# Transformer block with sparse latent, windowed and dense attention and routed experts

A Trainium2 kernel in raw Bass, and a series of changes to it. Each change is traced through the code, then its result is given.

The kernel runs eight sequences of 256 tokens, two per trip, in four trips of a `Fori` on every engine. SP moves inputs, gathered scores and expert weights; PE writes matmuls and transposes into the eight banks of `ps`; DVE and ACT empty those banks into SBUF buffers such as `SAf`, `big`, `kto` and `wide`, which successive stages reuse; Pool splits the latent keys into three bf16 parts. Each trip goes through latent attention with selected keys, two windowed attention and feed-forward layers, a dense attention layer and routed experts, with layer normalisations along the way. Within a trip, order comes from semaphores raised by the producing instruction and from each engine's own queue. At the end of a trip every engine drains and raises `done`, after which Pool clears the pass semaphores and releases the others through `go`.

## The inputs

The reference program's inputs, by name, type and shape:

~~~text
L0_attn_x: float32 [8, 256, 128]
L0_attn_W_dkv: float32 [128, 32]
L0_attn_W_uk: float32 [32, 512]
L0_attn_W_uv: float32 [32, 512]
L0_attn_W_dq: float32 [128, 64]
L0_attn_W_uq: float32 [64, 512]
L0_attn_W_qr: float32 [64, 256]
L0_attn_W_kr: float32 [128, 32]
L0_attn_W_out: float32 [512, 128]
L0_attn_idx_wq: float32 [128, 256]
L0_attn_idx_wk: float32 [128, 64]
L0_attn_idx_w: float32 [4]
L0_attn_raw_delta: float32 [16]
L0_ffn_wqkv: float32 [2, 128, 1536]
L0_ffn_q_scale: float32 [2, 64]
L0_ffn_k_scale: float32 [2, 64]
L0_ffn_wo: float32 [2, 512, 128]
L0_ffn_ln_g: float32 [2, 128]
L0_ffn_ln_b: float32 [2, 128]
L0_ffn_w1: float32 [2, 128, 682]
L0_ffn_b1: float32 [2, 682]
L0_ffn_w2: float32 [2, 341, 128]
L0_ffn_b2: float32 [2, 128]
L0_c: float32 [8, 128]
L0_wmod: float32 [128, 768]
L1_attn_W_qkv: float32 [384, 128]
L1_attn_b_qkv: float32 [384]
L1_attn_W_out: float32 [128, 128]
L1_attn_b_out: float32 [128]
L1_ffn_gate_w: float32 [16, 128]
L1_ffn_expert_bias: float32 [16]
L1_ffn_w_gate: float32 [16, 128, 128]
L1_ffn_w_up: float32 [16, 128, 128]
L1_ffn_w_down: float32 [16, 128, 128]
L1_ffn_shared_gate_w: float32 [128, 128]
L1_ffn_shared_up_w: float32 [128, 128]
L1_ffn_shared_down_w: float32 [128, 128]
L1_c: float32 [8, 128]
L1_wmod: float32 [128, 768]
~~~

## The kernel

This version passes the check below. Parts that the changes do not touch are left out, as marked.

~~~python
import math
from contextlib import ExitStack
import numpy as np
import concourse.bass as bass
from concourse import mybir
F32 = mybir.dt.float32
BF16 = mybir.dt.bfloat16
U32 = mybir.dt.uint32
ALU = mybir.AluOpType
ACT = mybir.ActivationFunctionType
AX = mybir.AxisListType
P = 128
B, L, D = 8, 256, 128
NB = 2
PASSES = B // NB
NT = NB * L // P
W = NB * L
H, DH, DR, DC, DQ = 8, 64, 32, 32, 64
IH = 4
LW, RANKS = 64, 32
GT = L - LW
GP = 4
NG = GT // GP
GF = DC + 2 * DR
WIN = 64
HID = 341
SETUP = ("weights_loaded", "cols_set", "setup_exp", "c_act_ready", "delta_ready", "delta_sin", "mod_mm", "absorb_mm",
         "setup_done", "dve_setup_step", "act_setup_step")
HC = [128, 128, 85]
E1, TOPK = 16, 8
H1, D1 = 16, 8
WMAX = 192
EXCLUDED, FORWARD, TAKEN = -3.0e38, -1.0e30, -3.4e38
MASKED = -1.0e30
SCALE_A = float(DH + DR) ** -0.5
SCALE_1 = 1.0 / math.sqrt(D1)
ROUTE = 2.826
LN_AND_EXP = "natural_log_exp_and_others"
LN_SHIFT = 65536.0
def shape_constants():
    f = np.float32
    c = {}
    c["ident"] = np.eye(P, dtype=f)
    theta = (1.0 / np.float32(10000.0) ** (2.0 * np.arange(DR // 2, dtype=f) / DR)).astype(f)
    pos = np.arange(L)
    turned = np.where(pos < LW, pos, 2 * pos - (LW - 1))
    ang = np.stack([turned, pos, pos]).astype(f)[:, :, None] * theta
    ang = ang.reshape(3, 2, P, DR // 2).transpose(2, 0, 1, 3).reshape(P, 6, DR // 2).astype(np.float64)
    c["rope_cos"], c["rope_sin"] = np.cos(ang).astype(f), np.sin(ang).astype(f)
    rank = np.arange(LW, LW + RANKS).astype(f)[None, :] * np.tile(theta, 2)[:, None]
    rank = rank.astype(np.float64)
    one = np.ones((DC, RANKS))
    c["rank_a"] = np.concatenate([one, np.cos(rank), np.sin(rank)]).astype(f)
    c["rank_b"] = np.concatenate([one, -np.sin(rank), np.cos(rank)]).astype(f)
    half = np.arange(0, DH, 2, dtype=f)
    inv = (1.0 / np.float32(10000.0) ** (half / DH)).astype(f)
    fr = (np.arange(L, dtype=f)[:, None] * inv[None, :]).astype(np.float64)
    fr = np.concatenate([fr, fr], 1)
    base = ((half + 0.4 * DH) / (1.4 * DH)).astype(np.float64)
    power = (np.arange(L) - L // 2) / float(WIN // 2)
    sc = base[None, :] ** power[:, None]
    sc = np.concatenate([sc, sc], 1)
    sign = np.concatenate([-np.ones(DH // 2), np.ones(DH // 2)])
    x = np.stack([np.cos(fr) * sc, np.cos(fr) / sc, np.sin(fr) * sc * sign, np.sin(fr) / sc * sign], 1)
    c["xpos"] = x.reshape(2, P, 4 * DH).transpose(1, 0, 2).astype(f)
    i = np.arange(P)[:, None]
    j0, j1 = np.arange(P)[None, :], LW + np.arange(WMAX)[None, :]
    ok0 = np.where(i < LW, j0 < LW + RANKS, (j0 <= i) & (j0 > i - LW))
    ok1 = (j1 <= i + P) & (j1 > i + P - LW)
    c["mask_a"] = np.where(np.concatenate([ok0, ok1], 1), 0, MASKED).astype(f)
    ok0 = (j0 <= i) & (j0 >= i - WIN)
    ok1 = (j1 <= i + P) & (j1 >= i + P - WIN)
    c["mask_w"] = np.where(np.concatenate([ok0, ok1], 1), 0, MASKED).astype(f)
    s0, s1 = np.arange(LW + RANKS)[None, :], np.arange(WMAX)[None, :]
    m0 = np.where(s0 < LW, np.where(s0 <= i - LW, 0, EXCLUDED), np.where(s0 > i, FORWARD, EXCLUDED))
    m0[:LW] = 0
    m1 = np.where(s1 <= i + P - LW, 0, EXCLUDED)
    c["mask_i"] = np.concatenate([m0, m1], 1).astype(f)
    c["source"] = (np.arange(P)[:, None] + np.array([[0, P]])).astype(f)
    return c
class Steps:
    def __init__(self, eng, sem):
        self.eng, self.sem, self.n = eng, sem, 0
    def mark(self, ins):
        ins.then_inc(self.sem, 1)
        self.n += 1
        return self.n
    def wait(self, n=None):
        self.eng.wait_ge(self.sem, self.n if n is None else n)
    def link(self, ins):
        self.mark(ins)
        self.wait()
def program(nc, A, out, idx_scratch, score_scratch):
    ctx = ExitStack()
    with ctx:
        def sb(name, shape, dt=F32):
            return ctx.enter_context(nc.sbuf_tensor(name, shape, dt))
        done = ctx.enter_context(nc.semaphore("pass_done"))
        go = {n: ctx.enter_context(nc.semaphore("go_" + n)) for n in ("sp", "act", "dve", "pe")}
        sems = {}
        def sig(name):
            if name not in sems:
                sems[name] = ctx.enter_context(nc.semaphore(name))
            return sems[name]
        SAf = sb("SAf", [P, 4096])
        loads = []
        def weight(name, shape, src=None):
            t = sb("w_" + name, shape)
            loads.append((t[tuple(slice(None) for _ in shape)], A[name] if src is None else src))
            return t
# ... lines 111 to 149 left out
        xg = region[:, parts[3]:parts[4]].rearrange("p (i n) -> p i n", i=3)
        big = sb("big", [P, 2048])
        wmod = SAf[:, 0:12 * D].rearrange("p (l n) -> p l n", l=2)
        uqT = SAf[0:DH, 1536:2048].rearrange("p (h n) -> p h n", h=H)
# ... lines 154 to 156 left out
        xpos = SAf[:, 3584:4096].rearrange("p (t n) -> p t n", t=2)
        qk_scale = big[:, 0:512].rearrange("p (l n) -> p l n", l=2)
        rope_cos = big[:, 512:608].rearrange("p (i n) -> p i n", i=6)
        rope_sin = big[:, 608:704].rearrange("p (i n) -> p i n", i=6)
        rope_t = big[:, 704:896].rearrange("p (s i n) -> p s i n", s=2, i=6)
        for name, t in (("xpos", xpos), ("rope_cos", rope_cos), ("rope_sin", rope_sin), ("wmod", wmod), ("uqT", uqT), ("ukT", ukT), ("uvT", uvT), ("w_out0", w_out0)):
            loads.append((t, A[name]))
# ... lines 164 to 181 left out
        x_tok = sb("x_tok", [P, NT, D])
        y_tok = big[:, 0:W].rearrange("p (k n) -> p k n", k=NT)
        xT = sb("xT", [P, W])
        fT = sb("fT", [P, W])
        hT = sb("hT", [P, W])
        sh = sb("sh", [P, NB, L])
        mod = sb("mod", [P, 12, NB])
        cqT = sb("cqT", [DQ, W])
        kvsrc = sb("kvsrc", [P, NT, GF])
        ckv_b = sb("ckv_b", [P, NB, DC])
        ckv_c = sb("ckv_c", [LW, NB, DC])
        kr_abs = sb("kr_abs", [P, NT, DR])
        kr_raw = sb("kr_raw", [P, NT, DR])
        ka = sb("ka", [P, NT, 2, DC + DR])
        kaT = sb("kaT", [P, W])
        kv_part = [sb(n, [P, NT, GF], BF16) for n in ("kv_hi", "kv_mid", "kv_lo")]
        kv_rem = SAf[:, 0:2 * NT * GF].rearrange("p (s k n) -> p s k n", s=2, k=NT)
        xc, sq, rstd = big[:, 0:W], big[:, W:2 * W], big[:, 2 * W:3 * W]
        irel = big[:, 0:2 * IH * WMAX].rearrange("p (s h n) -> p s h n", s=2, h=IH)
        qa = sb("qa", [P, H, DC + DR])
        qb = sb("qb", [P, H, GF])
        qaT = sb("qaT", [P, 4, W])
        qbT = sb("qbT", [GF, NB, GT, H])
        iscore = sb("iscore", [P, NB, LW + RANKS + WMAX])
        top8 = sb("top8", [P, NT, RANKS])
        topi = sb("topi", [P, NT, RANKS], U32)
        topb = sb("topb", [P, NT, RANKS], BF16)
        kto = sb("kto", [P, 4096])
        q_abs, q_mu, q_c, q_s = (kto[:, 256 * i:256 * i + 256] for i in range(4))
        hot0 = kto[:, 0:3072].bitcast(BF16)
        oTa = kto[:, 3072:4096].rearrange("p (i n) -> p i n", i=2)
        kT = kto[:, 0:2048].rearrange("p (i n) -> p i n", i=4)
        oT = kto[:, 2048:4096].rearrange("p (i n) -> p i n", i=4)
        hot1 = big[:, 0:LW * RANKS // 2].bitcast(BF16)
        wide = sb("wide", [P, GT * RANKS])
        gath = wide[0:GF, :]
        idxb = wide[:, 3072:6144].bitcast(BF16)
        og = wide[0:DC, 0:GT * H].rearrange("p (t h) -> p t h", h=H)
        qiT = wide[:, 0:1024].rearrange("p (i n) -> p i n", i=2)
        kiT = wide[:, 1024:1536]
# ... lines 222 to 227 left out
        PT = sb("PT", [P, 4, 512])
        mx = sb("mx", [P, 16, H])
        nb = sb("nb", [P, 16, H])
        ls = sb("ls", [P, 16, H])
        rl = sb("rl", [P, 16, H])
        ssq = sb("ssq", [P, NT, 2 * H])
        rs = sb("rs", [P, NT, 2 * H])
        cqs = sb("cqs", [P, NT, H])
        rt = sb("rt", [P, 8, NT * E1])
        rsm = sb("rsm", [P, 4 * NT + 8 * NT])
        combT = sb("combT", [E1, W])
        ps = ctx.enter_context(nc.psum_tensor("ps", [P, 8, 512], F32))
        def pass_end(eng, name):
            eng.drain().then_inc(done, 1)
            eng.wait_ge(go[name], 1)
            eng.sem_clear(go[name])
        def cols(k):
            return slice(P * k, P * k + P)
        def bcols(b):
            return slice(L * b, L * b + L)
        def keys(T):
            return P if T == 0 else WMAX
        def key_cols(b, T):
            return slice(L * b, L * b + P) if T == 0 else slice(L * b + LW, L * b + L)
        def SA(T, width):
            return SAf[:, 2048 * T:2048 * T + H * width].rearrange("p (h n) -> p h n", h=H)
        def bc(ap, axis, n):
            v = ap.unsqueeze(axis)
            shape = list(v.shape)
            shape[axis] = n
            return v.broadcast_to(shape)
        SCORE_BANKS = {0: [(0, (0, 2, 4, 6)), (1, (1, 3, 5, 7))],
                       1: [(0, (0, 2)), (1, (1, 3)), (2, (4, 6)), (3, (5, 7))]}
        UNITS = {0: [(0, 0), (4, 0)], 1: [(0, 0), (0, 1), (4, 0), (4, 1)]}
        UNITS_BEFORE = [0, 2, 6, 8]
        block = ctx.enter_context(nc.Block())
        @block.sync
        def _(sp):
            for dst, src in loads:
                sp.dma_start(dst, src).then_inc(sig("weights_loaded"), 16)
            for dst, src in rows:
                n = dst.shape[-1] if len(dst.shape) == 2 else dst.shape[1] * dst.shape[2]
                flat = dst[:, :] if len(dst.shape) == 2 else dst[:, :, :].rearrange("p a n -> p (a n)")
                sp.dma_start(flat, src.to_broadcast([P, n])).then_inc(sig("weights_loaded"), 16)
            with sp.Fori(0, PASSES) as it:
                src = A["x"][bass.ds(NB * it, NB), :, :].rearrange("b (t p) d -> p (b t) d", p=P)
                sp.dma_start(x_tok[:, :, :], src).then_inc(sig("x_loaded"), 16)
                for b in range(NB):
                    sp.wait_ge(sig("top_ready"), 2 * b + 2)
                    first = LW * RANKS
                    sp.dma_start(idx_scratch[b, 0:first].rearrange("(p r) -> p r", r=RANKS),
                                 topb[LW:P, 2 * b, :]).then_inc(sig("idx_saved"), 16)
                    sp.dma_start(idx_scratch[b, first:].rearrange("(p r) -> p r", r=RANKS),
                                 topb[:, 2 * b + 1, :]).then_inc(sig("idx_saved"), 16)
                def spread(b):
                    sp.wait_ge(sig("idx_saved"), 32 * NB)
                    if b > 0:
                        sp.wait_ge(sig("gscore_mm"), 3 * b)
                        sp.wait_ge(sig("gathT_mm"), 3 * b)
                    sp.dma_start(idxb, idx_scratch[b:b + 1, :].to_broadcast([P, GT * RANKS]))\
                      .then_inc(sig("idx_spread"), 16)
                spread(0)
                for b in range(NB):
                    for n in range(3):
                        sp.wait_ge(sig("gsc_ready"), 3 * b + n + 1)
                        to = score_scratch[b, n, :].rearrange("(m q c) -> q m c", q=4, c=512)
                        sp.dma_start(to, gsc[:, n, :]).then_inc(sig("gsc_saved"), 16)
                    if b + 1 < NB:
                        spread(b + 1)
                    for n in range(3):
                        sp.wait_ge(sig("gsc_saved"), 48 * (b + 1))
                        T, p0 = (0, LW) if n == 0 else (1, LW * (n - 1))
                        if n == 0 and b > 0:
                            sp.wait_ge(sig("pt_mm"), 6 * b)
                            sp.wait_ge(sig("xg_loaded"), 192 * b)
                        dst = SA(T, keys(T) + RANKS)
                        for t in range(GP):
                            own = score_scratch[b, n, :].rearrange("(t h g u r) -> t u g h r", t=GP, h=H, g=16, u=GP)
                            sp.dma_start(dst[p0 + t:p0 + LW:GP, :, keys(T):], own[t, t])\
                              .then_inc(sig(f"gsc_back{T}"), 16)
                    for T in range(2):
                        sp.wait_ge(sig("att_prob"), 2 * b + T + 1)
                        for n in ([0] if T == 0 else [1, 2]):
                            p0 = LW if n == 0 else LW * (n - 1)
                            for t in range(GP):
                                sp.dma_start(xg[:, n, RANKS * t:RANKS * t + RANKS],
                                             SA(T, keys(T) + RANKS)[p0 + t:p0 + LW:GP, :, keys(T):])\
                                  .then_inc(sig("xg_loaded"), 16)
                sp.wait_ge(sig("a_out"), 2 * NB)
                for i in range(3):
                    sp.dma_start(experts[:, i, :, :], A["experts"][:, i, :, :]).then_inc(sig("experts_loaded"), 16)
                sp.wait_ge(sig("y_ready"), 1)
                dst = out[bass.ds(NB * it, NB), :, :].rearrange("b (t p) d -> p (b t) d", p=P)
                sp.dma_start(dst, y_tok[:, :, :]).then_inc(sig("y_stored"), 16)
                sp.wait_ge(sig("y_stored"), 16)
                pass_end(sp, "sp")
        @block.vector
        def _(dve):
            st = Steps(dve, sig("dve_setup_step"))
            dve.memset(mean_mat[:, :], 1.0 / P).then_inc(sig("cols_set"), 1)
            dve.memset(eps_col[:, :], 1e-5).then_inc(sig("cols_set"), 1)
            dve.memset(one_col[:, :], 1.0).then_inc(sig("cols_set"), 1)
            dve.memset(shift_col[:, :], 0.5 * math.log(LN_SHIFT)).then_inc(sig("cols_set"), 1)
            st.mark(dve.memset(sh[:, :, :], 0.0))
            dve.wait_ge(sig("weights_loaded"), 16 * (len(loads) + len(rows)))
# ... lines 333 to 380 left out
            with dve.Fori(0, PASSES) as it:
                st = Steps(dve, sig("dve_step"))
                st.link(dve.tensor_copy(mod[:, :, :], modT[:, :, bass.ds(NB * it, NB)]))
                def layernorm(n, src, modulate, nout):
                    dve.wait_ge(sig("ln_mean"), n + 1)
                    dve.tensor_tensor(xc, src, ps[:, 0, :], ALU.subtract).then_inc(sig("ln_centered"), 1)
                    dve.wait_ge(sig("ln_centered"), n + 1)
                    dve.wait_ge(sig("ln_rstd"), n + 1)
                    st.link(dve.tensor_tensor(xc, xc, rstd, ALU.mult))
                    modulate()
                def by_batch(c, s, dst):
                    def go_():
                        for b in range(NB):
                            dve.tensor_scalar(dst[:, bcols(b)], xc[:, bcols(b)], mod[:, c, b:b + 1], mod[:, s, b:b + 1],
                                              ALU.mult, ALU.add).then_inc(sig("ln_out"), 1)
                    return go_
# ... lines 397 to 403 left out
                def tile_scores(a, T, width, mask):
                    dve.wait_ge(sig("att_mm"), a + 1)
                    n, off = keys(T), P * T
                    for bank, heads in SCORE_BANKS[T]:
                        k = len(heads)
                        ins = dve.tensor_tensor(
                            SA(T, width)[:, heads[0]:heads[-1] + 1:2, 0:n],
                            ps[:, bank, 0:k * n].rearrange("p (h n) -> p h n", h=k),
                            bc(mask[:, off:off + n], 1, k), ALU.add)
                    ins.then_inc(sig("att_evac"), 1)
                    dve.wait_ge(sig("att_evac"), a + 1)
                def tile_norm(a, T, width):
                    dve.wait_ge(sig("att_exp"), a + 1)
                    st.link(dve.reciprocal(rl[:, a % 4, :], ls[:, a % 4, :]))
                    v = SA(T, width)[:, :, :]
                    dve.tensor_tensor(v, v, bc(rl[:, a % 4, :], 2, width), ALU.mult).then_inc(sig("att_prob"), 1)
                def tile_pt(a, T):
                    for u in range(len(UNITS[T])):
                        if u % 2:
                            dve.wait_ge(sig("pt_mm"), 12 * (a // 4) + UNITS_BEFORE[a % 4] + u + 1)
                            rows_ = P if UNITS[T][u][1] == 0 else LW
                            dve.tensor_copy(PT[0:rows_, u, :], ps[0:rows_, 4 + u % 3, :]).then_inc(sig("pt_dve"), 1)
# ... lines 426 to 468 left out
                for k in range(NT):
                    T = k % 2
                    raw = ps[:, 5 + k % 2, 0:H * DR]
                    dve.wait_ge(sig("q2_log"), k + 1)
                    st.link(dve.scalar_tensor_tensor(q_mu, raw, 0.0, q_abs, ALU.max, ALU.add))
                    if k > 0:
                        dve.wait_ge(sig("q_turned"), k)
                    for s, dsts in ((0, (qa[:, :, DC:],)), (1, (qb[:, :, DC:2 * DC], qb[:, :, 2 * DC:]))):
                        C, Sn = ropeC[:, 2 * s + T, :], ropeS[:, 2 * s + T, :]
                        st.mark(dve.tensor_tensor(v8(q_c), v8(q_mu), bc(C, 1, H), ALU.mult))
                        st.mark(dve.tensor_tensor(v8(q_s)[:, :, 0:16], v8(q_mu)[:, :, 16:32], bc(Sn[:, 0:16], 1, H), ALU.mult))
                        st.link(dve.tensor_tensor(v8(q_s)[:, :, 16:32], v8(q_mu)[:, :, 0:16], bc(Sn[:, 16:32], 1, H), ALU.mult))
                        for dst in dsts:
                            dve.tensor_tensor(dst, v8(q_c), v8(q_s), ALU.add).then_inc(sig("q_ready"), 1)
                        dve.wait_ge(sig("q_ready"), 3 * k + (1, 3)[s])
                    dve.wait_ge(sig("q_turned"), k + 1)
                    t0, t1, p0 = (0, LW, LW) if T == 0 else (LW, GT, 0)
                    for i in range(2):
                        src = ps[0:GF, 3 + i, :].rearrange("p (h t) -> p t h", h=4)[:, p0:P, :]
# ... lines 488 to 504 left out
                for b in range(NB):
# ... lines 506 to 511 left out
                    for T in range(2):
                        a = 2 * b + T
                        tile_scores(a, T, keys(T) + RANKS, mask_a)
                        dve.wait_ge(sig(f"gsc_back{T}"), 64 * (1 + T) * (b + 1))
                        tile_max(a, T, keys(T) + RANKS, None)
                    for T in range(2):
                        tile_norm(2 * b + T, T, keys(T) + RANKS)
                    for T in range(2):
                        tile_pt(2 * b + T, T)
                    dve.wait_ge(sig("a_out"), 2 * b + 2)
                    xb = xT[:, bcols(b)]
                    st.link(dve.scalar_tensor_tensor(xb, ps[:, 4, 0:L], mod[:, 2, b:b + 1], xb, ALU.mult, ALU.add))
                    xl = xT[:, L * b + LW:L * b + L]
                    dve.scalar_tensor_tensor(xl, ps[:, 5, 0:GT], mod[:, 2, b:b + 1], xl, ALU.mult, ALU.add)\
                       .then_inc(sig("x_updated"), 1)
                dve.wait_ge(sig("x_updated"), 2)
                layernorm(1, xT[:, :], by_batch(4, 3, fT), 4)
                dve.wait_ge(sig("ln_out"), 4)
                def shift(n):
                    v = fT[:, :].rearrange("p (b t) -> p b t", b=NB)
                    dve.tensor_copy(sh[0:64, :, :], v[0:64, :, :]).then_inc(sig("shifted"), 1)
                    dve.tensor_copy(sh[64:P, :, 1:L], v[64:P, :, 0:L - 1]).then_inc(sig("shifted"), 1)
                    dve.wait_ge(sig("shifted"), 2 * n + 2)
                for l in range(2):
                    shift(2 * l)
                    for k in range(NT):
                        T = k % 2
                        m = NT * l + k
                        dve.wait_ge(sig("qk_squared"), m + 1)
                        pb = 2 * (k % 2)
                        v3 = lambda ap: ap.rearrange("p (s h n) -> p s h n", s=2, h=H)
                        qk = ps[:, pb:pb + 2, :].rearrange("p s (h n) -> p s h n", h=H)
                        r0, r1 = v3(big[:, 0:1024]), v3(big[:, 1024:2048])
                        tab = xtab[:, l, T, :].rearrange("p (c s n) -> p c s n", c=2, s=2)
                        if m > 0:
                            dve.wait_ge(sig("qk_turned"), m)
                        hh_ = DH // 2
                        st.mark(dve.tensor_tensor(r0, qk, bc(tab[:, 0, :, :], 2, H), ALU.mult))
                        st.mark(dve.tensor_tensor(r1[:, :, :, 0:hh_], qk[:, :, :, hh_:], bc(tab[:, 1, :, 0:hh_], 2, H), ALU.mult))
                        st.link(dve.tensor_tensor(r1[:, :, :, hh_:], qk[:, :, :, 0:hh_], bc(tab[:, 1, :, hh_:], 2, H), ALU.mult))
                        st.mark(dve.tensor_tensor(big[:, 0:1024], big[:, 0:1024], big[:, 1024:2048], ALU.add))
                        st.link(dve.tensor_reduce(ssq[:, k, :], SAf[:, 1024 * (k % 2):1024 * (k % 2) + 1024]
                                                  .rearrange("p (h n) -> p h n", n=DH), AX.X, ALU.add))
                        dve.tensor_scalar(ssq[:, k, :], ssq[:, k, :], 1e-24, None, ALU.max).then_inc(sig("ssq_ready"), 1)
                        dve.wait_ge(sig("rs_ready"), m + 1)
                        nt = nb[:, 14:16, :].rearrange("p u h -> p (u h)")
                        st.link(dve.tensor_tensor(nt, ssq[:, k, :], rs[:, k, :], ALU.mult))
                        st.link(dve.scalar_tensor_tensor(nt, nt, -0.5, rs[:, k, :], ALU.mult, ALU.mult))
                        st.link(dve.scalar_tensor_tensor(rs[:, k, :], nt, 1.5, rs[:, k, :], ALU.add, ALU.mult))
                        st.mark(dve.tensor_scalar(cqs[:, k, :], rs[:, k, 0:H], 8.0, None, ALU.mult))
                        kk = big[:, 512:1024].rearrange("p (h n) -> p h n", h=H)
                        dve.tensor_tensor(kk, kk, bc(rs[:, k, H:], 2, DH), ALU.mult).then_inc(sig("qk_ready"), 1)
                        dve.wait_ge(sig("qk_turned"), m + 1)
                        dve.tensor_copy(kT[:, :, cols(k)], ps[:, 7, :].rearrange("p (i n) -> p i n", i=4))\
                           .then_inc(sig("k_copied"), 1)
                    for k in range(NT):
                        T, a = k % 2, 4 + 4 * l + k
                        if k >= 2:
# ... lines 570 to 580 left out
                    def affine():
                        dve.tensor_scalar(hT[:, :], xc, ln_gb[:, l, 0:1], ln_gb[:, l, 1:2], ALU.mult, ALU.add)\
                           .then_inc(sig("ln_out"), 1)
# ... lines 584 to 594 left out
                for b in range(NB):
                    dve.scalar_tensor_tensor(xT[:, bcols(b)], fT[:, bcols(b)], mod[:, 5, b:b + 1], xT[:, bcols(b)],
                                             ALU.mult, ALU.add).then_inc(sig("x_updated"), 1)
                dve.wait_ge(sig("x_updated"), 4)
                layernorm(4, xT[:, :], by_batch(7, 6, hT), 8)
                for m in range(4):
                    dve.wait_ge(sig("qk1_mm"), 2 * m + 2)
                    dve.tensor_scalar(kT[:, m, :], ps[:, 4 + m, :], b1k[:, m:m + 1], None, ALU.add).then_inc(sig("k1_copied"), 1)
                for u in range(2 * NT):
# ... lines 604 to 606 left out
                    st.link(dve.tensor_reduce(mx[:, u, :].rearrange("p (g j) -> p g j", j=2), sc, AX.X, ALU.max))
                    dve.tensor_scalar(nb[:, u, :], mx[:, u, :], -SCALE_1, None, ALU.mult).then_inc(sig("l1_bias"), 1)
                    def back(u):
                        k, half = u // 2, u % 2
# ... lines 611 to 617 left out
                        dve.tensor_tensor(att1[:, k, o].rearrange("p (j g n) -> p g j n", j=2, g=4),
                                          ps[:, 7, P * k + 64 * half:P * k + 64 * half + 64]
                                          .rearrange("p (j g n) -> p g j n", j=2, g=4),
                                          bc(rl[:, u, :].rearrange("p (g j) -> p g j", j=2), 3, D1), ALU.mult)\
                           .then_inc(sig("att1_ready"), 1)
                    if u > 0:
                        back(u - 1)
                back(u)
                dve.wait_ge(sig("l1_out"), 1)
                for b in range(NB):
                    st.link(dve.tensor_scalar(xc[:, bcols(b)], ps[:, 1, bcols(b)], b1o[:, 0:1], mod[:, 8, b:b + 1],
                                              ALU.add, ALU.mult))
                    dve.tensor_tensor(xT[:, bcols(b)], xT[:, bcols(b)], xc[:, bcols(b)], ALU.add).then_inc(sig("x_updated"), 1)
                dve.wait_ge(sig("x_updated"), 6)
                layernorm(5, xT[:, :], by_batch(10, 9, hT), 10)
                v4 = lambda ap: ap.rearrange("p (k e) -> p k e", e=E1)
# ... lines 634 to 663 left out
                for b in range(NB):
                    dve.scalar_tensor_tensor(xT[:, bcols(b)], ps[:, 6, bcols(b)], mod[:, 11, b:b + 1], xT[:, bcols(b)],
                                             ALU.mult, ALU.add).then_inc(sig("x_updated"), 1)
                pass_end(dve, "dve")
        @block.scalar
        def _(act):
# ... lines 670 to 673 left out
            act.activation(ang[:, 0, :], delta_row[:, :], ACT.Exp, scale=-1.0).then_inc(sig("setup_exp"), 1)
            act.activation(dcol[:, 0:1], delta_col[:, :], ACT.Exp, scale=-1.0).then_inc(sig("setup_exp"), 1)
            act.wait_ge(sig("delta_ready"), 2)
            for t in (ang, dcol[:, :].unsqueeze(2)):
                for i in range(2):
                    act.activation(t[:, 5 + i, :], t[:, 3 + i, :], ACT.Sin).then_inc(sig("delta_sin"), 1)
            act.wait_ge(sig("setup_done"), 1)
            with act.Fori(0, PASSES) as it:
                st = Steps(act, sig("act_step"))
                act.preload_act_table_set(LN_AND_EXP)
                act.wait_ge(sig("x_turned"), 1)
                act.activation(xT[:, :], ps[:, 0, :], ACT.Copy).then_inc(sig("xT_copied"), 1)
                def layernorm(n):
                    act.wait_ge(sig("ln_centered"), n + 1)
                    act.activation(sq, xc, ACT.Square).then_inc(sig("ln_squared"), 1)
                    act.wait_ge(sig("ln_var"), n + 1)
                    st.link(act.activation(rstd, ps[:, 1, :], ACT.Ln, bias=eps_col[:, :]))
                    act.activation(rstd, rstd, ACT.Exp, scale=-0.5).then_inc(sig("ln_rstd"), 1)
                def tile_exp(a, T, width, scale):
                    act.wait_ge(sig("att_bias"), a + 1)
                    for h in range(H):
                        v = SA(T, width)[:, h, :]
                        ins = act.activation(v, v, ACT.Exp, bias=nb[:, a % 4, h:h + 1],
                                             scale=SCALE_A if scale is None else scale[:, h:h + 1],
                                             accum_out=ls[:, a % 4, h:h + 1])
                    ins.then_inc(sig("att_exp"), 1)
                def tile_pt(a, T):
                    for u in range(0, len(UNITS[T]), 2):
                        act.wait_ge(sig("pt_mm"), 12 * (a // 4) + UNITS_BEFORE[a % 4] + u + 1)
                        act.activation(PT[:, u, :], ps[:, 4 + u % 3, :], ACT.Copy).then_inc(sig("pt_act"), 1)
# ... lines 704 to 731 left out
                for k in range(NT):
                    act.wait_ge(sig("q2_mm"), k + 1)
                    if k > 0:
                        act.wait_ge(sig("q_ready"), 3 * k)
                    st.link(act.activation(q_abs, ps[:, 5 + k % 2, 0:H * DR], ACT.Abs))
                    st.link(act.activation(q_abs, q_abs, ACT.Exp, scale=-1.0))
                    act.activation(q_abs, q_abs, ACT.Ln, bias=one_col[:, :]).then_inc(sig("q2_log"), 1)
                    if k > 0:
                        act.wait_ge(sig("q_turned"), k)
# ... lines 741 to 774 left out
                for l in range(2):
# ... lines 776 to 779 left out
                    for k in range(NT):
                        m = NT * l + k
                        act.wait_ge(sig("qk_mm"), m + 1)
                        if k >= 2:
                            act.wait_ge(sig("ssq_ready"), m - 1)
                        act.activation(SAf[:, 1024 * (k % 2):1024 * (k % 2) + 1024]
                                       .rearrange("p (s n) -> p s n", s=2),
                                       ps[:, 2 * (k % 2):2 * (k % 2) + 2, :], ACT.Square).then_inc(sig("qk_squared"), 1)
                        act.wait_ge(sig("ssq_ready"), m + 1)
                        st.link(act.activation(rs[:, k, :], ssq[:, k, :], ACT.Ln, scale=LN_SHIFT))
                        act.activation(rs[:, k, :], rs[:, k, :], ACT.Exp, scale=-0.5, bias=shift_col[:, :])\
                           .then_inc(sig("rs_ready"), 1)
                        for j in range(2 * k, 2 * k + 2):
# ... lines 793 to 802 left out
                            tile_out(a - 1, oT)
                    tile_pt(a, T)
                    tile_out(a, oT)
                    layernorm(2 + l)
                    for c in range(3):
                        m = HC[c]
                        act.wait_ge(sig("f_g"), 3 * l + c + 1)
                        act.activation(PT[0:m, c, :], ps[0:m, 3 + c, :], ACT.Gelu, bias=b1[0:m, l, 1, c:c + 1])\
                           .then_inc(sig("f_gelu"), 1)
                    act.preload_act_table_set(LN_AND_EXP)
                layernorm(4)
                for m in range(4):
                    act.wait_ge(sig("qk1_mm"), 2 * m + 1)
                    act.activation(qaT[:, m, :], ps[:, m, :], ACT.Identity, bias=b1q[:, m:m + 1]).then_inc(sig("q1_copied"), 1)
                act.wait_ge(sig("v1_mm"), 1)
                act.activation(v1[:, :, :], ps[:, 4, :].rearrange("p (k n) -> p k n", k=NT), ACT.Copy).then_inc(sig("v1_copied"), 1)
                def probs(u):
                    return SAf[:, 2048 * (u % 2):2048 * (u % 2) + 2048].rearrange("p (e n) -> p e n", e=8)
                for u in range(2 * NT):
# ... lines 822 to 824 left out
                    for e in range(8):
                        ins = act.activation(probs(u)[:, e, :], ps[:, e // 2, L * (e % 2):L * (e % 2) + L], ACT.Exp,
                                             bias=nb[:, u, e:e + 1], scale=SCALE_1, accum_out=ls[:, u, e:e + 1])
                    ins.then_inc(sig("l1_exp"), 1)
                    def back(u):
# ... lines 830 to 851 left out
        def _(pe):
# ... lines 853 to 872 left out
            with pe.Fori(0, PASSES) as it:
# ... lines 874 to 877 left out
                def layernorm(n, src):
                    mm(ps[:, 0, :], mean_mat[:, :], src, start=True, stop=True).then_inc(sig("ln_mean"), 1)
                    pe.wait_ge(sig("ln_squared"), n + 1)
                    mm(ps[:, 1, :], mean_mat[:, :], sq, start=True, stop=True).then_inc(sig("ln_var"), 1)
                def tile_scores(a, T, kk):
                    b, k = (a % 4) // 2, a % 4
                    n = keys(T)
                    for bank, heads in SCORE_BANKS[T]:
                        for j, h in enumerate(heads):
                            r = slice(DH * (h % 2), DH * (h % 2) + DH)
                            last = mm(ps[:, bank, n * j:n * j + n], qaT[r, h // 2, cols(k)], kk(r, h, key_cols(b, T)),
                                      start=True, stop=True)
                    last.then_inc(sig("att_mm"), 1)
                def tile_pt(a, T, width):
                    for u, (h0, c) in enumerate(UNITS[T]):
                        first, n = (0, P) if c == 0 else (P, LW)
                        if u == 3:
                            pe.wait_ge(sig("pt_act"), pt_act(a) + 1)
                        for i in range(4):
                            last = pe.transpose(ps[0:n, 4 + u % 3, P * i:P * i + P],
                                                SA(T, width)[:, h0 + i, first:first + n], ident[:, :])
                        last.then_inc(sig("pt_mm"), 1)
                def pt_act(a):
                    return 6 * (a // 4) + UNITS_BEFORE[a % 4] // 2
# ... lines 902 to 999 left out
                pe.wait_ge(sig("ka_copied"), 1)
                for b in range(NB):
                    for T in range(2):
                        a = 2 * b + T
                        if a > 0:
                            pe.wait_ge(sig("att_evac"), a)
                        if b > 0:
                            pe.wait_ge(sig("pdiag_ready"), 4 * b)
                            pe.wait_ge(sig("og_ready"), 3 * b)
                            pe.wait_ge(sig("x_updated"), b)
                        tile_scores(a, T, lambda r, h, c: kaT[r, c])
                    for T in range(2):
                        a = 2 * b + T
                        pe.wait_ge(sig("att_prob"), a + 1)
                        if a > 0:
                            pe.wait_ge(sig("att_pv"), a)
                        tile_pt(a, T, keys(T) + RANKS)
                        lat = {(0, 0): kvsrc[:, 2 * b, 0:DC], (1, 0): ckv_b[:, b, :], (1, 1): ckv_c[:, b, :]}
                        tile_pv(a, T, DC, lambda h, c: lat[T, c])
# ... lines 1019 to 1035 left out
                    for h in range(H):
                        last = mm(ps[:, 5, 0:GT], w_vo[:, h, :], og[:, :, h], start=(h == 0), stop=(h == H - 1))
                    last.then_inc(sig("a_out"), 1)
                pe.wait_ge(sig("x_updated"), 2)
                layernorm(1, xT[:, :])
                for l in range(2):
# ... lines 1042 to 1049 left out
                    for k in range(NT):
                        m = NT * l + k
                        if k >= 2:
                            pe.wait_ge(sig("qk_ready"), m - 1)
                            pe.wait_ge(sig("qk_squared"), m - 1)
                        x = sh[:, k // 2, P * (k % 2):P * (k % 2) + P]
                        bank = 2 * (k % 2)
                        mm(ps[:, bank, :], x, wqkv[:, l, 0:512], start=True, stop=True)
                        mm(ps[:, bank + 1, :], x, wqkv[:, l, 512:1024], start=True, stop=True).then_inc(sig("qk_mm"), 1)
                        for j in range(2 * k, 2 * k + 2):
                            if j < 6:
# ... lines 1061 to 1065 left out
                        for i in range(4):
                            pe.transpose(ps[:, 6, P * i:P * i + P], big[:, P * i:P * i + P], ident[:, :])
                        for i in range(4):
                            last = pe.transpose(ps[:, 7, P * i:P * i + P], big[:, 512 + P * i:512 + P * i + P], ident[:, :])
# ... lines 1070 to 1103 left out
                    last.then_inc(sig("f_down"), 1)
                pe.wait_ge(sig("x_updated"), 4)
                layernorm(4, xT[:, :])
                pe.wait_ge(sig("ln_out"), 8)
# ... lines 1108 to 1115 left out
                def probs(u):
                    return SAf[:, 2048 * (u % 2):2048 * (u % 2) + 2048].rearrange("p (e n) -> p e n", e=8)
                def back1(u):
# ... lines 1119 to 1122 left out
                            pe.wait_ge(sig("l1_pt_act"), 2 * u)
                            pe.wait_ge(sig("l1_pt_dve"), 2 * u)
                            pe.wait_ge(sig("l1_pv"), u)
                        if z == 3:
                            pe.wait_ge(sig("l1_pt_act"), 2 * u + 1)
                        for i in range(4):
                            e, c = 2 * z + i // 2, i % 2
                            last = pe.transpose(ps[:, 4 + z % 3, P * i:P * i + P], probs(u)[:, e, P * c:P * c + P], ident[:, :])
                        last.then_inc(sig("l1_turned"), 1)
                    if u > 0:
                        pe.wait_ge(sig("att1_ready"), u)
                    for z in range(4):
                        pe.wait_ge(sig("l1_pt_act" if z % 2 == 0 else "l1_pt_dve"), 2 * u + z // 2 + 1)
                        for i in range(4):
                            e, c = 2 * z + i // 2, i % 2
                            head = 8 * half + 4 * (e % 2) + e // 2
                            last = mm(ps[:, 7, P * k + D1 * head:P * k + D1 * head + D1], PT[:, z, P * i:P * i + P],
                                      v1[:, 2 * b + c, D1 * head:D1 * head + D1], start=(c == 0), stop=(c == 1))
                    last.then_inc(sig("l1_pv"), 1)
                pe.wait_ge(sig("v1_copied"), 1)
# ... lines 1143 to 1156 left out
                back1(u)
                pe.wait_ge(sig("att1_ready"), 2 * NT)
                for k in range(NT):
                    last = pe.transpose(ps[:, 0, cols(k)], att1[:, k, :], ident[:, :])
                last.then_inc(sig("att1_turned"), 1)
                pe.wait_ge(sig("att1_copied"), 1)
                mm(ps[:, 1, :], w1o[:, :], hT[:, :], start=True, stop=True).then_inc(sig("l1_out"), 1)
                pe.wait_ge(sig("x_updated"), 6)
                layernorm(5, xT[:, :])
                pe.wait_ge(sig("ln_out"), 10)
# ... lines 1167 to 1191 left out
                for e in range(E1 + 1):
# ... lines 1193 to 1195 left out
                    if e + 2 <= E1:
                        expert_in(e + 2)
                        expert_weight(e + 2)
                pe.wait_ge(sig("x_updated"), 8)
                for k in range(NT):
                    last = pe.transpose(ps[:, 7, cols(k)], xT[:, cols(k)], ident[:, :])
# ... lines 1202 to 1204 left out
        def _(pool):
            pool.wait_ge(sig("setup_done"), 1)
            with pool.Fori(0, PASSES) as it:
                pool.memset(pdiag[:, :, :, :], 0.0).then_inc(sig("pdiag_zero"), 1)
                pool.wait_ge(sig("kvsrc_ready"), 1)
                hi, mid, lo = kv_part
                pool.tensor_copy(hi[:, :, :], kvsrc[:, :, :]).then_inc(sig("kv_split"), 1)
                pool.wait_ge(sig("kv_split"), 1)
                pool.tensor_tensor(kv_rem[:, 0, :, :], kvsrc[:, :, :], hi[:, :, :], ALU.subtract).then_inc(sig("kv_split"), 1)
                pool.wait_ge(sig("kv_split"), 2)
                pool.tensor_copy(mid[:, :, :], kv_rem[:, 0, :, :]).then_inc(sig("kv_split"), 1)
                pool.wait_ge(sig("kv_split"), 3)
                pool.tensor_tensor(kv_rem[:, 1, :, :], kv_rem[:, 0, :, :], mid[:, :, :], ALU.subtract)\
                    .then_inc(sig("kv_split"), 1)
                pool.wait_ge(sig("kv_split"), 4)
                pool.tensor_copy(lo[:, :, :], kv_rem[:, 1, :, :]).then_inc(sig("kv_split"), 1)
                pool.drain().then_inc(done, 1)
                pool.wait_ge(done, 5)
                pool.sem_clear(done)
                for name in sorted(sems):
                    if name not in SETUP:
                        pool.sem_clear(sems[name])
                for name in sorted(go):
                    pool.sem_inc(go[name], 1)
def lay_out(a):
# ... lines 1230 to 1246 left out
    o["delta_col"] = np.tile(n["L0_attn_raw_delta"], GF // (DR // 2)).reshape(GF, 1)
# ... lines 1248 to 1280 left out
def kernel(**inputs):
# ... lines 1282 to 1285 left out
    A = {k: nc.dram_tensor("in_" + k, v.shape, mybir.dt.from_np(v.dtype), kind="ExternalInput").ap()
         for k, v in arrays.items()}
    out = nc.dram_tensor("out_x", (B, L, D), F32, kind="ExternalOutput").ap()
    idx = nc.dram_tensor("idx_scratch", (NB, GT * RANKS), BF16, kind="Internal").ap()
    scores = nc.dram_tensor("score_scratch", (NB, 3, P * 512), F32, kind="Internal").ap()
# ... lines 1291 to 1294 left out
~~~

## The check

Each version is built for the chip and then run in the instruction-level simulator with its race detector on. The run must end, and the outputs must be finite and agree with the reference within bounds. A version can fail by a data race (a PSUM bank conflict among them), a semaphore race, a deadlock, NaN or inf, wrong values, a read of memory that it has not written, or a refusal by the build. The simulator fills memory that was never written with NaN and refuses most reads of bytes that still belong to an earlier tile.

## Change 1, to the kernel above

~~~diff
--- before.py
+++ after.py
@@ -35,7 +35,6 @@
 SCALE_A = float(DH + DR) ** -0.5
 SCALE_1 = 1.0 / math.sqrt(D1)
 ROUTE = 2.826
-LN_AND_EXP = "natural_log_exp_and_others"
 LN_SHIFT = 65536.0
 def shape_constants():
     f = np.float32
@@ -554,10 +553,6 @@
                                                   .rearrange("p (h n) -> p h n", n=DH), AX.X, ALU.add))
                         dve.tensor_scalar(ssq[:, k, :], ssq[:, k, :], 1e-24, None, ALU.max).then_inc(sig("ssq_ready"), 1)
                         dve.wait_ge(sig("rs_ready"), m + 1)
-                        nt = nb[:, 14:16, :].rearrange("p u h -> p (u h)")
-                        st.link(dve.tensor_tensor(nt, ssq[:, k, :], rs[:, k, :], ALU.mult))
-                        st.link(dve.scalar_tensor_tensor(nt, nt, -0.5, rs[:, k, :], ALU.mult, ALU.mult))
-                        st.link(dve.scalar_tensor_tensor(rs[:, k, :], nt, 1.5, rs[:, k, :], ALU.add, ALU.mult))
                         st.mark(dve.tensor_scalar(cqs[:, k, :], rs[:, k, 0:H], 8.0, None, ALU.mult))
                         kk = big[:, 512:1024].rearrange("p (h n) -> p h n", h=H)
                         dve.tensor_tensor(kk, kk, bc(rs[:, k, H:], 2, DH), ALU.mult).then_inc(sig("qk_ready"), 1)
@@ -680,7 +675,6 @@
             act.wait_ge(sig("setup_done"), 1)
             with act.Fori(0, PASSES) as it:
                 st = Steps(act, sig("act_step"))
-                act.preload_act_table_set(LN_AND_EXP)
                 act.wait_ge(sig("x_turned"), 1)
                 act.activation(xT[:, :], ps[:, 0, :], ACT.Copy).then_inc(sig("xT_copied"), 1)
                 def layernorm(n):
@@ -809,7 +803,6 @@
                         act.wait_ge(sig("f_g"), 3 * l + c + 1)
                         act.activation(PT[0:m, c, :], ps[0:m, 3 + c, :], ACT.Gelu, bias=b1[0:m, l, 1, c:c + 1])\
                            .then_inc(sig("f_gelu"), 1)
-                    act.preload_act_table_set(LN_AND_EXP)
                 layernorm(4)
                 for m in range(4):
                     act.wait_ge(sig("qk1_mm"), 2 * m + 1)
@@ -1006,7 +999,6 @@
                         if b > 0:
                             pe.wait_ge(sig("pdiag_ready"), 4 * b)
                             pe.wait_ge(sig("og_ready"), 3 * b)
-                            pe.wait_ge(sig("x_updated"), b)
                         tile_scores(a, T, lambda r, h, c: kaT[r, c])
                     for T in range(2):
                         a = 2 * b + T
~~~

The change drops the Newton refinement of `rs` in the query-key normalisation, both `preload_act_table_set` calls with their constant, and PE's `x_updated` wait before `tile_scores`. Two things are to be checked: whether PE's writes to banks 4 and 5 of `ps` for batch 1 follow DVE's reads of them for batch 0, and whether `rs` from `Ln` and `Exp` alone stays within the bounds.

DVE reads `ps[:, 4, 0:L]` and `ps[:, 5, 0:GT]` for batch 0 at the end of its first batch trip. In batch 1 PE first runs `tile_scores`, and `SCORE_BANKS` names only banks 0 to 3. Its next writes are `tile_pt`'s transposes into `4 + u % 3`, behind `pe.wait_ge(sig("att_prob"), a + 1)` with a = 2. Batch 0 raises `att_prob` twice; the third increment comes from `tile_norm` in DVE's batch 1 trip, behind both reads on an in-order queue. The reads are over before banks 4 and 5 are written.

`rs` is `Ln` of 65536 times `ssq`, then `Exp` with scale -0.5 and bias 0.5 ln 65536, so the shift cancels and the reciprocal root remains. The Trainium skill's page "ScalarE: Activation LUTs" puts `exp` within 187 ULP over [-10, 10], about 2e-5. `layernorm` takes `rstd` from the same pair unrefined. The `rs_ready` wait still precedes both readers of `rs`, and the build places a table load wherever an activation needs one.

Verdict: it passes the check.

Result: the version passed the check.

## Change 2, on top of change 1

~~~diff
--- before.py
+++ after.py
@@ -999,6 +999,7 @@
                         if b > 0:
                             pe.wait_ge(sig("pdiag_ready"), 4 * b)
                             pe.wait_ge(sig("og_ready"), 3 * b)
+                            pe.wait_ge(sig("x_updated"), b)
                         tile_scores(a, T, lambda r, h, c: kaT[r, c])
                     for T in range(2):
                         a = 2 * b + T
@@ -1121,8 +1122,6 @@
                             e, c = 2 * z + i // 2, i % 2
                             last = pe.transpose(ps[:, 4 + z % 3, P * i:P * i + P], probs(u)[:, e, P * c:P * c + P], ident[:, :])
                         last.then_inc(sig("l1_turned"), 1)
-                    if u > 0:
-                        pe.wait_ge(sig("att1_ready"), u)
                     for z in range(4):
                         pe.wait_ge(sig("l1_pt_act" if z % 2 == 0 else "l1_pt_dve"), 2 * u + z // 2 + 1)
                         for i in range(4):
~~~

The change puts PE's `x_updated` wait before `tile_scores` back and removes PE's `att1_ready` wait ahead of the value matmuls in `back1`. Two things are to be checked: whether every matmul of `back1(u)` into bank 7, from `z = 0` on, follows DVE's read of unit `u - 1` there, and whether its `start=True` matmuls leave columns still to be read intact.

DVE's `back(u - 1)` reads 64 columns of bank 7 and raises `att1_ready`. For unit 7, PE's `z = 0` matmul now stands behind `l1_pt_act` 15, `l1_pt_dve` 14 and `l1_pv` 7. `l1_pv` is PE's own count. `l1_pt_dve` had to be 2 * 6 + 2 = 14 before the `z = 3` matmuls of unit 6, so it was 14 before the sums that DVE reads were complete. `l1_pt_act` reports ACT's copy for unit 7; the `nb` that ACT's exponentials of unit 7 use is written in DVE's trip u = 7 ahead of `back(u - 1)`, and no trip 8 follows. None of the three shows that unit 6 was read.

`start=True` at c = 0 clears written-bits over bank 7, not data, and the c = 1 matmul into the same columns follows directly, so columns 384 to 447 keep their values. But the Trainium skill's page "PSUM — Partial Sum Buffer" states that two engines in one bank and quadrant collide whatever the columns. PE may write columns 448 onward while DVE reads: a race on bank 7.

Verdict: it fails with a data race.

Result: the version failed with a data race.

~~~text
PsumBankConflict: PSUM bank conflict (core 0): PE WRITE(ps) and the earlier DVE READ(ps) both use PSUM bank 7, partitions 0-31, and nothing orders them: the earlier instruction is DVE instruction #501 and engine PE is only synchronized with DVE instructions through #500. Two engines may not access one 2048-byte PSUM bank within the same 32-partition quadrant at the same time, reads included and whether or not their bytes overlap (here partitions 0-127 on DVE and 0-127 on PE): the bank is one single-ported RAM per partition and the hardware does not arbitrate. On trn2 the NEFF runs to completion and NRT reports TRAINIUM_NC_ERROR_TYPE_PSUM_COLLISION (NRT_EXEC_COMPLETED_WITH_ERR, code 1004), a colliding read can return corrupted data and a colliding Activation or DVE write is mostly dropped; measured for every pairing of a PE write, an Activation read or write and a DVE read or write in one block, clean across quadrants and across banks. Order the two with a semaphore wait, or put them on different banks. (neuron-cc's scheduler fences such pairs, in a pass concourse does not run; Tile serializes the accesses to each PSUM bank.)
[cut]
~~~

## Change 3, on top of change 1

~~~diff
--- before.py
+++ after.py
@@ -517,11 +517,12 @@
                         tile_norm(2 * b + T, T, keys(T) + RANKS)
                     for T in range(2):
                         tile_pt(2 * b + T, T)
+                for b in range(NB):
                     dve.wait_ge(sig("a_out"), 2 * b + 2)
                     xb = xT[:, bcols(b)]
-                    st.link(dve.scalar_tensor_tensor(xb, ps[:, 4, 0:L], mod[:, 2, b:b + 1], xb, ALU.mult, ALU.add))
+                    st.link(dve.scalar_tensor_tensor(xb, ps[:, 4 + 2 * b, 0:L], mod[:, 2, b:b + 1], xb, ALU.mult, ALU.add))
                     xl = xT[:, L * b + LW:L * b + L]
-                    dve.scalar_tensor_tensor(xl, ps[:, 5, 0:GT], mod[:, 2, b:b + 1], xl, ALU.mult, ALU.add)\
+                    dve.scalar_tensor_tensor(xl, ps[:, 5 + 2 * b, 0:GT], mod[:, 2, b:b + 1], xl, ALU.mult, ALU.add)\
                        .then_inc(sig("x_updated"), 1)
                 dve.wait_ge(sig("x_updated"), 2)
                 layernorm(1, xT[:, :], by_batch(4, 3, fT), 4)
@@ -536,7 +537,7 @@
                     for k in range(NT):
                         T = k % 2
                         m = NT * l + k
-                        dve.wait_ge(sig("qk_squared"), m + 1)
+                        dve.wait_ge(sig("qk_mm"), m + 1)
                         pb = 2 * (k % 2)
                         v3 = lambda ap: ap.rearrange("p (s h n) -> p s h n", s=2, h=H)
                         qk = ps[:, pb:pb + 2, :].rearrange("p s (h n) -> p s h n", h=H)
@@ -549,6 +550,7 @@
                         st.mark(dve.tensor_tensor(r1[:, :, :, 0:hh_], qk[:, :, :, hh_:], bc(tab[:, 1, :, 0:hh_], 2, H), ALU.mult))
                         st.link(dve.tensor_tensor(r1[:, :, :, hh_:], qk[:, :, :, 0:hh_], bc(tab[:, 1, :, hh_:], 2, H), ALU.mult))
                         st.mark(dve.tensor_tensor(big[:, 0:1024], big[:, 0:1024], big[:, 1024:2048], ALU.add))
+                        dve.wait_ge(sig("qk_squared"), m + 1)
                         st.link(dve.tensor_reduce(ssq[:, k, :], SAf[:, 1024 * (k % 2):1024 * (k % 2) + 1024]
                                                   .rearrange("p (h n) -> p h n", n=DH), AX.X, ALU.add))
                         dve.tensor_scalar(ssq[:, k, :], ssq[:, k, :], 1e-24, None, ALU.max).then_inc(sig("ssq_ready"), 1)
@@ -999,6 +1001,7 @@
                         if b > 0:
                             pe.wait_ge(sig("pdiag_ready"), 4 * b)
                             pe.wait_ge(sig("og_ready"), 3 * b)
+                            pe.wait_ge(sig("x_updated"), b)
                         tile_scores(a, T, lambda r, h, c: kaT[r, c])
                     for T in range(2):
                         a = 2 * b + T
~~~

The change moves DVE's attention update of `xT` into its own batch loop reading banks `4 + 2 * b` and `5 + 2 * b`, delays its `qk_squared` wait, and restores PE's `x_updated` wait. Two things are to be checked: whether DVE can first raise `x_updated` without work PE issues after that wait, and whether those banks hold each batch's sums when read.

DVE's first increment of `x_updated` now stands in a second `for b in range(NB):` loop, entered after the first loop has run both batches. In the first loop, b = 1 starts tile a = 2, and its `tile_scores` waits for `att_mm` 3. PE raises `att_mm` once per tile, so tiles 0 and 1 leave it at 2. Before tile 2 PE meets `pe.wait_ge(sig("x_updated"), b)` with b = 1, and that count is 0. PE needs DVE's second loop; DVE needs the matmuls behind PE's wait. Neither moves, and ACT at `att_bias` 3 and SP at `att_prob` 3 stand behind DVE's tile 2.

The banks hold a second fault. PE still writes `ps[:, 5, 0:GT]` for either batch, so bank 7 would lack batch 1's sum, and `tile_pt` of batch 1 would have rewritten batch 0's banks 4 and 5. Further on, with `qk_squared` delayed, DVE would read the `qk` banks while ACT reads them for `ACT.Square`. Both lie past the wait at which DVE is stopped, so the deadlock comes first.

Verdict: it deadlocks.

Result: the version deadlocked.

~~~text
DeadlockException: Deadlock detected!
simulate(): machine quiescent with 52 timeline(s) still parked — deadlock:
  core 0 I-1494: parked on DeviceAcquire { device: Engine { engine: Activation, component: WAIT_STAGE }, role: OTHER, parts: DeviceParts { mask: 65535, mode: 0 } }
  core 0 I-1494: parked on SemWait { wait: SyncWait { sync_type: semaphore, id: 152, ant_name: Some("att_bias"), wait_mode: sem_ge_imm, wait_value: Some(3), wait_reg: None }, receive_overhead_ns: 8 }
  core 0 I-1495: parked on DeviceAcquire { device: Engine { engine: Activation, component: WAIT_STAGE }, role: OTHER, parts: DeviceParts { mask: 65535, mode: 0 } }
  core 0 I-1496: parked on DeviceAcquire { device: Engine { engine: Activation, component: WAIT_STAGE }, role: OTHER, parts: DeviceParts { mask: 65535, mode: 0 } }
[cut]
~~~

## Change 4, to the kernel above

~~~diff
--- before.py
+++ after.py
@@ -1006,7 +1006,6 @@
                         if b > 0:
                             pe.wait_ge(sig("pdiag_ready"), 4 * b)
                             pe.wait_ge(sig("og_ready"), 3 * b)
-                            pe.wait_ge(sig("x_updated"), b)
                         tile_scores(a, T, lambda r, h, c: kaT[r, c])
                     for T in range(2):
                         a = 2 * b + T
~~~

The change removes PE's wait on `x_updated` before `tile_scores` in the second batch and alters nothing else. Two things are to be checked: whether PE's first writes to banks 4 and 5 of `ps` in batch 1 follow DVE's batch 0 reads of them, and whether the remaining waits order the writes of `tile_scores` to banks 0 to 3 after their last readers.

DVE empties batch 0's bank 4 in the `xb` instruction, which `st.link` waits out, and bank 5 in the `xl` instruction after it. In batch 1 PE issues `tile_scores` for tiles 2 and 3 and then stops at `att_prob` 3. Only then does `tile_pt` transpose its two units of T = 0 into banks 4 and 5. Batch 0 left `att_prob` at 2; the third increment is `tile_norm(2, ...)`, which DVE issues after `xb`, `xl` and the evacuation of tiles 2 and 3. The Trainium skill's page "PSUM — Partial Sum Buffer" calls VectorE's queue strict FIFO, so both reads precede those writes.

`tile_scores` writes banks 0 and 1 for T = 0 and 0 to 3 for T = 1. DVE's `tile_scores` reads them and raises `att_evac` on each tile's last read. PE asks for `att_evac` 2 before tile 2 and 3 before tile 3, so each earlier tile has been read; `pdiag_ready` 4 and `og_ready` 3 also stand. The `xl` instruction that raises `x_updated` reads bank 5, and the matmuls read `qaT` and `kaT`, not `xT`.

Verdict: it passes the check.

Result: the version passed the check.
